# A change to a kernel

A Trainium2 kernel in raw Bass. Each change is traced through the code before it is run; then its result is given, and at the end why.

## The inputs

From the reference program:

~~~python
kernel_name = 'mk_seq_preln_d1_jaxref_r4_f8d974'
~~~

The reference program's inputs, by name, type and shape:

~~~text
L0_attn_x: float32 [4, 1024, 256]
L0_attn_ln_g: float32 [256]
L0_attn_ln_b: float32 [256]
L0_attn_Wq: float32 [256, 1024]
L0_attn_Wk: float32 [256, 1024]
L0_attn_Wv: float32 [256, 1024]
L0_attn_Wo: float32 [1024, 256]
L0_ffn_w1: float32 [1024, 256]
L0_ffn_b1: float32 [1024]
L0_ffn_w2: float32 [256, 1024]
L0_ffn_b2: float32 [256]
~~~

## The kernel

This version passes the check below. Parts that the changes do not touch are left out, as marked.

~~~python
from contextlib import ExitStack
import concourse.bass as bass
from concourse import mybir
P = 128
ALU = mybir.AluOpType
ACT = mybir.ActivationFunctionType
AX = mybir.AxisListType
F32 = mybir.dt.float32
F16 = mybir.dt.float16
BATCH, SEQ, DM = 4, 1024, 256
HEADS, HD, RANK = 16, 64, 8
CHUNK = P
CPB = SEQ // CHUNK
NCH = BATCH * CPB
PAIRS = HEADS // 2
QUADS = 4
KT = DM // P
HALF = HD // 2
FF = 1024
FT = FF // P
BANK = 512
NBANKS = 8
RIDGE, LN_EPS, SCALE, DECAY = 1e-4, 1e-5, 0.125, 0.9
GROUPS = (1, 1) + (2,) * 15
FIRST = tuple(sum(GROUPS[:g]) for g in range(len(GROUPS)))
TURNS = tuple(range(NCH))
BANKS = dict(T=1, KL=1, LG=1, KT=1, KA=1, KB=1, VA=1, VB=1, G=2, FT=2, FB=1, QT=1, SP=1, SX=1, SV=2, S=1, U=2, W=2, Y=2, YT=1, Z=1, ZT=1, BQ=1, BO=1,
             NB=1, AU=1, AT=1, Y3=1, HID=2, OUT=1)
PE_WEIGHT = dict(T=.31, KL=1.72, LG=.55, KT=1.72, KA=1.72, KB=1.72, VA=1.72, VB=1.72, G=1.9, FT=.93, FB=.45, QT=1.25, SP=1.25, SX=1.3, SV=1.46, S=.75, U=1.1,
                 W=1.1, Y=.8, YT=.45, Z=.75, ZT=.5, BQ=1.87, BO=1.87, NB=.57, AU=.95, AT=.95, Y3=.35, HID=1.87, OUT=1.85)
ACT_WEIGHT = dict(T=.95, KL=.65, LG=.35, KC=.65, KT=.65, KA=.65, KB=.65, VA=.65, VB=.65, G=1.35, FT=1.1, FB=.4, QT=.65, SP=.65, SX=2.4, SV=.95, S=.45, U=2.1,
                  W=1.2, Y=.9, YT=1.0, Z=.45, ZT=.55, BQ=.65, BO=.65, NB=.45, Y3=.45, GE0=2.2, GE1=2.2)
DVE_WEIGHT = dict(AU=.75, AT=1.4, X3=.45, Y3=.5, OUT=.95)
POOL_WEIGHT = dict(LO0=1.25, LO1=1.25)
SMALL = ("SP", "SX", "SV", "S", "U", "W", "Y", "YT", "Z", "ZT", "NB", "Y3")
FFN_PIECES = 11
QUERIES_FROM = 16
EARLY = 0
LN_WEIGHT = 1.75
MIX_FROM = 22
ALONE = 2.2
TURNS_AFTER = (5, 6, 7, 8)
LOAD = dict(LC=7.5, LS=7.5, LU=6.0, LF=5.0)
DVE_BEHIND = 1.2
def pivot_weight(t):
    return .65 + .00204 * HALF * (HALF - 1 - t)
def plan():
    order, where, before = [], {}, {}
    held = [None] * NBANKS
    taken = [0] * NBANKS
    free = [0.0] * NBANKS
    now = dict(pe=0.0, act=0.0, dve=5.0, pool=5.0)
# ... lines 53 to 59 left out
    def advance_dve():
        while True:
# ... lines 62 to 75 left out
                    order.append(("MSTORE", b))
                    now["dve"] = max(now["dve"], t) + 8.0
                    spread_at[b] = now["dve"] + 3.0
            for b, t in list(spread_at.items()):
                if t <= now["pe"]:
                    del spread_at[b]
                    order.append(("MI", b))
                    mask_at[b] = now["pe"] + 4.0
            for b, t in list(mask_at.items()):
                if t <= now["pe"]:
                    del mask_at[b]
                    order.append(("MB", b))
                    small_done[b] = now["pe"] + 3.0
            ripe = [s for s in waiting if open_at.get(s, 1e9) <= now["pe"]]
            if ripe and len(staged) < 2:
                s = min(ripe, key=lambda s: s[1] + 1.5 * s[0])
                waiting.remove(s)
                sweep_order.append(s)
                j = len(sweep_order) - 1
# ... lines 95 to 116 left out
    def follows(step, c):
        return dict(T=[("LN", c)], KL=[("T", c)], LG=[("KL", c)], KT=[("T", c)], KA=[("T", c)], KB=[("T", c)], VA=[("T", c)], VB=[("T", c)], G=[("VB", c)], SP=[("LC", c)], SX=[("SP", c)],
                    SV=[("SX", c)], S=[("LS", c)], U=[("S", c)], W=[("U", c // 2), ("LU", c // 2)] if step == "W" else [],
                    Y=[("W", 2 * c + 1)] if step == "Y" else [], YT=[("Y", c)], Z=[("YT", c)], BQ=[("YT", c)], ZT=[("Z", c)], BO=[("ZT", c)],
                    NB=[("LF", c), ("small", TURNS[c] // CPB)] if step == "NB" else [],
                    AU=[("NB", c)], AT=[("AU", c)], Y3=[("X3", c)], HID=[("Y3", c)], OUT=[("LO1", c)]).get(step, [])
    def frees(step, c):
        return dict(LC=[("SP", c - 1), ("SV", c - 2)], SP=[("SX", c - 2)], SX=[("SV", c - 1)], LS=[("U", c - 1)], LU=[("W", 2 * c - 1)],
                    S=[("U", c - 1)], U=[("W", 2 * c - 1)], W=[("Z", c // 2 - 1)], Y=[("YT", c - 1)], YT=[("BQ", c - 1)], Z=[("ZT", c - 1)], ZT=[("BO", c - 1)],
                    NB=[("AU", c - 2)]).get(step, [])
    def ready(step, c):
        return max([0.0] + [at.get(e, 1e9) for e in follows(step, c)] + [0.0 if e in where or e[1] < 0 else 1e9 for e in frees(step, c)])
    def bank(n):
        def key(k):
            t = max(free[k:k + n])
            beside = max(free[k ^ 1], now["pe"]) if n == 1 else 0.0
            return max(t, now["pe"]), -beside, k
        return min(range(0, NBANKS, n), key=key)
    def can_start(step, c):
        n = BANKS[step]
        k = bank(n)
        return max([now["pe"], ready(step, c)] + free[k:k + n])
    def put(step, c):
        order.append((step, c))
        if step in BANKS:
# ... lines 142 to 162 left out
        elif step in ACT_WEIGHT:
# ... lines 164 to 171 left out
        elif step in POOL_WEIGHT:
            now["pool"] = max(now["pool"], at["GE" + step[-1], c]) + POOL_WEIGHT[step]
            at[step, c] = now["pool"] + .1
        elif step in LOAD:
# ... lines 176 to 199 left out
        for step in ("KC", "KT", "VA", "VB", "T", "G") if c < EARLY else ("KA", "KB", "VA", "VB", "T", "G"):
# ... lines 201 to 205 left out
                main.append(turned.pop(0))
    def every(*steps, part=slice(None)):
        return [(step, e) for e in range(NCH // 2)[part] for step in steps]
    schur = [every("LC", "SP", "SX", "SV", part=slice(n, None, 2)) for n in range(2)]
    loads = [every("LS"), every("LU")]
    lead = [(step, 2 * e + n) if step == "W" else (step, e) for e in range(NCH // 2) for step, n in (("S", 0), ("U", 0), ("W", 0), ("W", 1))]
    tail = every("Y", "YT", "Z", "BQ", "ZT", "BO")
    turn = []
    for r in range(-4, turns + 3):
        for step, n in (("LF", r + 4), ("LO1", r - 1), ("AT", r + 1), ("LR", r + 3), ("OUT", r - 2), ("X3", r + 1), ("NB", r + 2),
                        ("HID", r), ("GE0", r), ("AU", r + 2), ("LO0", r), ("Y3", r + 1), ("GE1", r)):
            if 0 <= n < turns:
                turn.append((step, n))
    def settle(stream):
        while stream and stream[0][0] not in BANKS:
            step, c = stream[0]
            if step in ("LC", "LS", "LU"):
                if at.get(("swept", 0 if step == "LC" else 1, c // half_batch), 1e9) > now["pe"]:
                    return
                if ready(step, c) > now["pe"]:
                    return
            elif step == "LF" and ("BO", TURNS[c] // 2) not in where:
                return
            put(*stream.pop(0))
    streams = loads + schur + [main, tail, lead, turn]
    mixed = loads + schur + [tail, lead, main, turn]
    def pause():
        now["pe"] += .25
        advance_dve()
        for b in small_done:
            at["small", b] = small_done[b]
# ... lines 237 to 252 left out
ORDER, SWEEPS, WHERE, BEFORE = plan()
def build(nc, x, ln_g, ln_b, Wq, Wk, Wv, Wo, w1, b1, w2, b2, out):
    x_chunks = x.rearrange("b s d -> (b s) d").rearrange("(c p) d -> p c d", p=P)
    out_chunks = out.rearrange("b s d -> (b s) d").rearrange("(c p) d -> c p d", p=P)
    def scratch(name, shape):
        return nc.dram_tensor(name, shape, F32, kind="Internal").ap()
    res_d = scratch("res_d", [NCH, P, DM])
    gc_d = scratch("gc_d", [P, NCH, PAIRS, 3 * HALF])
    lead_in_d = scratch("lead_in_d", [NCH, HEADS, HALF, HALF])
    lead_d = scratch("lead_d", [BATCH, P, HALF, HD])
    comp_d = scratch("comp_d", [BATCH, P, HALF, HD])
    r_d = scratch("r_d", [NCH, P, PAIRS, HALF])
    sv_d = scratch("sv_d", [NCH, P, PAIRS // 2, 3 * HALF])
    f_d = scratch("f_d", [NCH, P, 2 * DM])
    m_d = scratch("m_d", [NCH, P, HALF])
    minv_d = scratch("minv_d", [BATCH, P, RANK, RANK])
    with ExitStack() as ctx:
        def sb(name, shape, dt=F32):
            return ctx.enter_context(nc.sbuf_tensor(name, shape, dt))
        def sem(name):
            return ctx.enter_context(nc.semaphore(name))
        psum = ctx.enter_context(nc.psum_tensor("psum", [P, NBANKS * BANK], F32))
# ... lines 275 to 302 left out
        gl0 = kv[:, 0].rearrange("p (c n) -> p c n", n=P)
        schur_mem = sb("schur_mem", [P, 4 * PAIRS * 3 * HALF + 2 * PAIRS * HD])
        gct = schur_mem[:, 0:4 * PAIRS * 3 * HALF].rearrange("p (e c h n) -> p e c h n", e=2, c=2, h=PAIRS)
        lp = schur_mem[:, 4 * PAIRS * 3 * HALF:].rearrange("p (c h n) -> p c h n", c=2, h=PAIRS)
        w1n = schur_mem[:, 0:FT * DM].rearrange("p (t d) -> p t d", d=DM)
        w2n = schur_mem[:, FT * DM:FT * DM + KT * FF].rearrange("p (t h) -> p t h", h=FF)
        pt = sb("pt", [P, 2, 2, PAIRS, HALF])
        xg = pt[:].rearrange("p e c h n -> p (e c h n)").rearrange("p (a k d) -> p a k d", a=2, k=2)
        lt = sb("lt", [P, 2, PAIRS, HALF])
        sv = sb("sv", [P, 2, PAIRS // 2, 3 * HALF])
        lps = sb("lps", [P, 2, PAIRS // 2, HD])
        vv = sb("vv", [P, 2, PAIRS // 2, HD])
        rr = sb("rr", [P, 2, PAIRS, HD])
        cu = sb("cu", [P, 2, 2, PAIRS // 2, HD])
        st = sb("st", [P, 2, PAIRS // 2, HALF])
        wmem = sb("wmem", [P, 2 * PAIRS * (2 * HD + HALF)])
        w = wmem[:, 0:2 * PAIRS * (HD + HALF)].rearrange("p (c k n) -> p c k n", c=2, n=HD + HALF)
        wt = wmem[:, 2 * PAIRS * (HD + HALF):].rearrange("p (c k n) -> p c k n", c=2, n=HD)
        wq = wmem[:, 0:KT * HEADS * HD].rearrange("p (t h) -> p t h", t=KT)
        absw = cu[:].rearrange("p u c s n -> p (u c s n)")
        zm = sb("zm", [P, 2, HD + HALF])
        zt = sb("zt", [P, 2 * QUADS * 2 * HALF])
# ... lines 325 to 361 left out
        eyes_placed = sem("eyes_placed")
# ... lines 363 to 377 left out
        sv_stored = sem("sv_stored")
        solve_loaded, sides_loaded = sem("solve_loaded"), sem("sides_loaded")
# ... lines 380 to 395 left out
        def wait(eng, s, value):
            if value > 0:
                eng.wait_ge(s, value)
        def is_filled(step, c):
            k, n = WHERE[step, c]
            return filled[k], n + 1
        def is_drained(step, c):
            k, n = WHERE[step, c]
            return drained[k], n + 1
        def place(step, c):
            k = WHERE[step, c][0]
            return psum[:, BANK * k:BANK * (k + BANKS[step])]
        def fill(step, c):
            return filled[WHERE[step, c][0]]
        def drain(step, c):
            return drained[WHERE[step, c][0]]
        def pieces(t, width):
            return t.rearrange("p (h n) -> p h n", n=width)
        def rows(q):
            return slice(HALF * q, HALF * (q + 1))
        def side(a):
            return slice(HD * a, HD * (a + 1))
        def y2(c, q, n):
            return w[:, c, QUADS * n + q, HD:]
        def z_columns(c, q, n):
            at = HALF * (2 * (QUADS * c + q) + n)
            return zt[:, at:at + HALF]
        HALF_BATCH = CPB // 2
        J = {s: j for j, s in enumerate(SWEEPS)}
        SWEEP_DMAS = (1, 4)
        PIV = 3
        PER_SWEEP = 1 + PIV * (HALF - 1) + 1
        @block.sync
        def _(sp):
# ... lines 430 to 440 left out
            for n in range(2):
                for a in range(2):
                    sp.dma_start(wo[side(a ^ n), n::2], wo_rows[n, a]).then_inc(wo_loaded, 16)
            sp.dma_start(b1c[:], b1.rearrange("(t p) -> p t", p=P), allow_slow_non_contiguous=True).then_inc(b1_loaded, 16)
            sp.dma_start(b2r[:], b2.rearrange("(a d) -> a d", a=1).broadcast_to([P, DM])).then_inc(b2_loaded, 16)
            def load_schur(e):
# ... lines 447 to 454 left out
                if e >= 2:
                    sp.wait_ge(*is_filled("SV", e - 2))
                for i in range(2):
                    sp.dma_start(gct[:, n, i], gc_d[:, c + i]).then_inc(schur_loaded[n], 16)
                if e:
                    sp.wait_ge(*is_filled("SP", e - 1))
                src = lead_d[b].rearrange("(c h a) t n -> a t c h n", c=CPB, a=2)[:, :, c % CPB:c % CPB + 2]
                for a in range(2):
                    sp.dma_start(lp[rows(2 * a)], src[a]).then_inc(schur_loaded[n], 16)
            def load_solve(e):
                b, c = e // HALF_BATCH, 2 * e
                if e == 0:
                    sp.wait_ge(eyes_placed, 4)
                if e % HALF_BATCH == 0:
                    sp.wait_ge(sweep_stored[J[1, b]], 16)
                    sp.wait_ge(sv_stored, 16 * HALF_BATCH * (b + 1))
                if e:
                    sp.wait_ge(*is_filled("U", e - 1))
                for i in range(2):
                    sp.dma_start(lps[:, i], comp_d[b].rearrange("(s c q) t n -> c (q t) s n", c=CPB, q=QUADS)[c % CPB + i]
                                 ).then_inc(solve_loaded, 16)
                    sp.dma_start(vv[:, i], sv_d[c + i][:, :, HALF:]).then_inc(solve_loaded, 16)
            def load_sides(e):
                b, c = e // HALF_BATCH, 2 * e
                if e % HALF_BATCH == 0:
                    for m in range(2):
                        sp.wait_ge(r_stored[m], 16 * HALF_BATCH // 2 * (b + 1))
                if e:
                    sp.wait_ge(*is_filled("W", c - 1))
                for i in range(2):
                    sp.dma_start(rr[:, i, :, 0:HALF], r_d[c + i]).then_inc(sides_loaded, 16)
                src = gc_d[:, c:c + 2].rearrange("r c (s u) n -> u r c s n", u=2)
                for a in range(2):
                    for u in range(2):
                        sp.dma_start(cu[rows(2 * a), u], src[u, rows(2 * a), :, :, HALF:]).then_inc(sides_loaded, 16)
            def load_factors(r):
                c = TURNS[r]
                sp.wait_ge(f_stored, 16 * (c // 2 + 1))
                if r >= 3:
                    sp.wait_ge(*is_filled("AU", r - 3))
                sp.dma_start(fl[:, r % 3], f_d[c]).then_inc(fac_loaded[r % 3], 16)
            def load_residual(r):
                if r == 0:
                    for m in range(2):
                        sp.wait_ge(res_stored[m], 16 * len(GROUPS[m::2]))
                if r >= 2:
                    sp.wait_ge(*is_drained("AT", r - 2))
                sp.dma_start(resl[:, r % 2], res_d[TURNS[r]]).then_inc(res_loaded[r % 2], 16)
            for step, c in ORDER:
# ... lines 504 to 513 left out
                                 ).then_inc(lead_in_stored[c % 2], 16)
                elif step == "LC":
                    load_schur(c)
                elif step == "SX":
                    sp.wait_ge(*is_drained("SX", c))
                    sp.dma_start(r_d[2 * c:2 * c + 2].rearrange("c p h n -> p c h n"), pt[:, c % 2]
                                 ).then_inc(r_stored[c % 2], 16)
                elif step == "SV":
                    sp.wait_ge(*is_drained("SV", c))
                    sp.dma_start(sv_d[2 * c:2 * c + 2].rearrange("c p s n -> p c s n"), sv[:]).then_inc(sv_stored, 16)
                elif step == "LS":
                    load_solve(c)
                elif step == "LU":
                    load_sides(c)
                elif step == "Z":
                    sp.wait_ge(*is_drained("Z", c))
                    sp.dma_start(m_d[2 * c:2 * c + 2].rearrange("c p n -> p c n"), zm[:, :, HD:]).then_inc(ms_stored, 16)
                elif step == "BO":
                    sp.wait_ge(*is_drained("BQ", c))
# ... lines 533 to 550 left out
            for n in range(2):
                sp.wait_ge(out_stored[n], 16 * NCH // 2)
        @block.gpsimd
        def _(pool):
            def load_x(g):
                pool.dma_start(xg[:, g % 2, 0:GROUPS[g]], x_chunks[:, FIRST[g]:FIRST[g] + GROUPS[g]]
                               ).then_inc(x_loaded[g % 2], 16)
# ... lines 558 to 565 left out
            def norm(g):
# ... lines 567 to 581 left out
                if g == 3:
                    nc.gpsimd.memset(rr[:], 0.0).then_inc(cleared, 1)
                if g == 4:
                    nc.gpsimd.memset(lt[:], 0.0).then_inc(cleared, 1)
# ... lines 586 to 588 left out
            def load_sweep(j):
# ... lines 590 to 595 left out
                eye = work[:, j % 2].rearrange("p i n -> p (i n)")[:, HALF::HD + 1]
                nc.gpsimd.memset(eye, 1.0).then_inc(work_cleared, 1)
                if which == 0:
                    for n in range(2):
                        pool.wait_ge(lead_in_stored[n], 16 * CPB // 2 * (b + 1 + max(0, b + 1 - EARLY // CPB)))
                    src = lead_in_d[CPB * b:CPB * (b + 1)].rearrange("c h r n -> (c h) r n")
                    pool.dma_start(buf[:, :, 0:HALF], src).then_inc(sweep_loaded[j], 16)
                else:
                    pool.wait_ge(sv_stored, 16 * HALF_BATCH * (b + 1))
                    for s in range(PAIRS // 2):
                        src = sv_d[CPB * b:CPB * (b + 1), :, s, 0:HALF].rearrange("c (q i) n -> (c q) i n", q=QUADS)
                        pool.dma_start(buf[rows(s), :, 0:HALF], src).then_inc(sweep_loaded[j], 16)
            def store_sweep(j):
                which, b = SWEEPS[j]
                pool.wait_ge(inverted, j + 1)
                pool.dma_start((lead_d, comp_d)[which][b], work[:, j % 2]).then_inc(sweep_stored[j], 16)
            def load_small(b):
                if b:
                    pool.wait_ge(m_inverted, b)
                nc.gpsimd.memset(msw[:, :, RANK:], 0.0).then_inc(m_cleared, 1)
                pool.wait_ge(m_cleared, 2 * b + 1)
                flat = msw[:].rearrange("p i n -> p (i n)")
                nc.gpsimd.memset(flat[:, RANK::2 * RANK + 1], 1.0).then_inc(m_cleared, 1)
                pool.wait_ge(ms_stored, 16 * HALF_BATCH * (b + 1))
                src = m_d[CPB * b:CPB * (b + 1)].rearrange("c (q u i) n -> u (c q) i n", q=QUADS, u=QUADS)
                for u in range(QUADS):
                    pool.dma_start(msw[rows(u), :, 0:RANK], src[u][:, :, RANK * u:RANK * (u + 1)]).then_inc(m_loaded, 16)
            def store_small(b):
                pool.wait_ge(m_inverted, b + 1)
                pool.dma_start(minv_d[b], minv[:]).then_inc(minv_stored, 16)
            def block_small(b):
                if b == 0:
                    pool.wait_ge(own_ready, 1)
                pool.wait_ge(mi_loaded[b], 256)
                if b >= 2:
                    pool.wait_ge(*is_filled("NB", CPB * (b - 1) - 1))
                for u in range(QUADS):
                    nc.gpsimd.tensor_scalar(mblock[:, b % 2, :, RANK * u:RANK * (u + 1)], mi[:, b % 2], own[:, u:u + 1], None, ALU.mult
                                            ).then_inc(m_blocked, 1)
            def biased(r):
                if r == 0:
                    pool.wait_ge(b2_loaded, 16)
                    pool.wait_ge(*is_filled("FB", 0))
                pool.wait_ge(*is_drained("AT", r))
                wait(pool, o_done, r - 3)
                nc.gpsimd.tensor_tensor(x2b[:, r % 4], x2, b2r[:], ALU.add).then_inc(x2b_done, 1)
            def low(r, n):
                if n == 0:
                    pool.wait_ge(high_done, r + 1)
                else:
                    pool.wait_ge(*is_drained("HID", r))
                t = slice(4 * n, 4 * n + 4)
                nc.gpsimd.tensor_tensor(hsplit[:, r % 2, 1, t].rearrange("p t r -> p (t r)"), ht[:, BANK * n:BANK * (n + 1)],
                                        hsplit[:, r % 2, 0, t].rearrange("p t r -> p (t r)"), ALU.subtract
                                        ).then_inc(low_done, 1)
# ... lines 651 to 675 left out
        def _(act):
            def query_weights(n):
                act.wait_ge(*is_filled("QT", n))
                nc.scalar.mul(wqt[:, 2 * n:2 * n + 2].rearrange("p h d -> p (h d)"), place("QT", n), SCALE
                              ).then_inc(drain("QT", n), 1)
            def place_eyes():
                act.wait_ge(eye_ready, 2)
                act.wait_ge(cleared, 2)
                for a in range(2):
                    sl = rows(2 * a + 1)
                    eye = ident[sl, sl].unsqueeze(1).broadcast_to([HALF, 2 * PAIRS, HALF])
                    nc.scalar.copy(rr[sl, :, :, HALF:].rearrange("p a h n -> p (a h) n"), eye).then_inc(eyes_placed, 1)
                    nc.scalar.copy(lt[sl].rearrange("p a h n -> p (a h) n"), eye).then_inc(eyes_placed, 1)
            def weights(n):
                if n == 0:
                    act.wait_ge(ffw_loaded, 32)
                if n < 4:
                    for t in range(2 * n, 2 * n + 2):
                        wait(act, abs_done, t)
                        nc.scalar.activation(absw[:, 0:DM], w1n[:, t], ACT.Abs, accum_out=alpha1[:, t:t + 1]).then_inc(abs_done, 1)
                elif n < 6:
                    t = n - 4
                    act.wait_ge(abs_done, FT + t)
                    nc.scalar.activation(absw, w2n[:, t], ACT.Abs, accum_out=alpha2[:, t:t + 1]
                                         ).then_inc(abs_done, 1)
                elif n < 10:
                    act.wait_ge(abs_done, FT + KT)
                    t = n - 6
                    part = w1n[:, 4 * t:4 * t + 4] if t < 2 else w2n[:, t - 2]
                    nc.scalar.activation(part, part, ACT.Sign).then_inc(sign_done, 1)
                else:
                    nc.scalar.mul(alpha1[:], alpha1[:], 1.0 / DM).then_inc(alpha_done, 1)
                    nc.scalar.mul(alpha2[:], alpha2[:], 1.0 / FF).then_inc(alpha_done, 1)
                    act.wait_ge(alpha_done, 2)
                    for t in range(KT):
                        nc.scalar.activation(diag[:, t], ident[:], ACT.Copy, scale=alpha2[:, t:t + 1]).then_inc(diag_done, 1)
                    nc.scalar.copy(ident16[:], ident[:]).then_inc(eye16_done, 1)
            def normalized(c):
                if c == 0:
                    act.wait_ge(consts_loaded, 32)
                act.wait_ge(*is_filled("T", c))
                for t in range(KT):
                    ins = nc.scalar.activation(xnt[:, c, t], place("T", c)[:, P * t:P * (t + 1)], ACT.Identity,
                                               scale=gain[:, t:t + 1], bias=bias[:, t:t + 1])
                ins.then_inc(drain("T", c), 1)
            def early_keys(c):
                act.wait_ge(*is_filled("KL", c))
                if c >= CPB:
                    act.wait_ge(keys_placed, c - CPB + 1)
                    act.wait_ge(*is_filled("LG", c - CPB))
                nc.scalar.copy(keys[:, c % CPB], place("KL", c)).then_inc(drain("KL", c), 1)
            def early_gram(c):
                act.wait_ge(*is_filled("LG", c))
                if c >= CPB:
                    act.wait_ge(*is_filled("G", CPB - 1))
                nc.scalar.copy(gl0[:, c % CPB], place("LG", c)[:, 0:P]).then_inc(drain("LG", c), 1)
            def by_halves(c):
                return kv[:, 0].rearrange("p (h u e) -> p h u e", u=2, e=HALF)
            def place_keys(c):
                if c % CPB == 0:
                    for n in range(2):
                        act.wait_ge(lead_in_stored[n], 16 * (c + CPB) // 2)
                else:
                    act.wait_ge(*is_filled("G", c - 1))
                act.wait_ge(*is_drained("KL", c))
                nc.scalar.copy(by_halves(c)[:, :, 0], pieces(keys[:, c % CPB], HALF)).then_inc(keys_placed, 1)
            def late_keys(c):
                act.wait_ge(*is_filled("KT", c))
                nc.scalar.copy(by_halves(c)[:, :, 1], pieces(place("KT", c), HALF)).then_inc(drain("KT", c), 1)
            def projected(step, c, n, half):
                act.wait_ge(*is_filled(step, c))
                if c:
                    act.wait_ge(*is_filled("G", c - 1))
                nc.scalar.copy(kv[:, n, BANK * half:BANK * (half + 1)], place(step, c)).then_inc(drain(step, c), 1)
            def gram(c):
                act.wait_ge(*is_filled("G", c))
                wait(act, gc_stored[c % 2], 16 * (c // 2))
                src = pieces(place("G", c), P)
                if c >= EARLY:
                    wait(act, lead_in_stored[c % 2], 16 * EARLY // 2 + 32 * ((c - EARLY) // 2))
                    nc.scalar.copy(gl[:, c % 2], src[:, :, 0:HALF])
                nc.scalar.copy(gc[:, c % 2], src[:, :, HALF:]).then_inc(drain("G", c), 1)
            def signs(n):
                act.wait_ge(*is_filled("FT", n))
                if n < 2:
                    dst = s1t[:, n]
                else:
                    dst = s2t[:, 4 * (n - 2):4 * (n - 1)].rearrange("p t d -> p (t d)")
                nc.scalar.copy(dst, place("FT", n)).then_inc(drain("FT", n), 1)
            def leading_inverse(e):
                act.wait_ge(*is_filled("SP", e))
                if e < 2:
                    act.wait_ge(res_ready, len(GROUPS))
                wait(act, r_stored[e % 2], 16 * (e // 2))
                nc.scalar.copy(pt[:, e % 2].rearrange("p c h n -> p (c h n)"), place("SP", e)).then_inc(drain("SP", e), 1)
            def crosses(e):
                act.wait_ge(*is_filled("SX", e))
                if e:
                    act.wait_ge(*is_filled("SV", e - 1))
                src = place("SX", e)
                for a in range(2):
                    nc.scalar.mul(lt[rows(2 * a)].rearrange("p c h n -> p (c h n)"), src[rows(2 * a)], -1.0)
                for a in range(2):
                    ins = nc.scalar.mul(pt[rows(2 * a + 1), e % 2].rearrange("p c h n -> p (c h n)"), src[rows(2 * a + 1)], -1.0)
                ins.then_inc(drain("SX", e), 1)
            def complements(e):
                act.wait_ge(*is_filled("SV", e))
                wait(act, sv_stored, 16 * e)
                nc.scalar.copy(sv[:].rearrange("p c s n -> p c (s n)"), pieces(place("SV", e), BANK)[:, :, 0:12 * HALF]
                               ).then_inc(drain("SV", e), 1)
            def comp_inverse(e):
                act.wait_ge(*is_filled("S", e))
                if e:
                    act.wait_ge(*is_filled("U", e - 1))
                nc.scalar.copy(st[:].rearrange("p c s n -> p (c s n)"), place("S", e)[:, 0:8 * HALF]
                               ).then_inc(drain("S", e), 1)
            def lower_rows(e):
                act.wait_ge(*is_filled("U", e))
                if e:
                    act.wait_ge(*is_filled("W", 2 * e - 1))
                for a in range(2):
                    sl = rows(2 * a + 1)
                    ins = nc.scalar.copy(cu[sl].rearrange("p u c s n -> p (u c s n)"), place("U", e)[sl])
                ins.then_inc(drain("U", e), 1)
            def solved(c):
                act.wait_ge(*is_filled("W", c))
                if c >= 2:
                    act.wait_ge(*is_filled("Z", c // 2 - 1))
                src = place("W", c).rearrange("p (n t q e) -> p n t q e", n=2, t=2, q=QUADS)
                nc.scalar.copy(w[:, c % 2, :, 0:HD].rearrange("p (n q) e -> p n q e", n=2), src[:, :, 0])
                nc.scalar.copy(wt[:, c % 2].rearrange("p (n q) e -> p n q e", n=2), src[:, :, 1]).then_inc(drain("W", c), 1)
            def basis_rows(e):
                act.wait_ge(*is_filled("Y", e))
                if e:
                    act.wait_ge(*is_filled("YT", e - 1))
                else:
                    act.wait_ge(cleared, 5)
                src = pieces(place("Y", e), BANK)[:, :, 0:4 * HD].rearrange("p b (c n e) -> p c b n e", c=2, n=2)
                for c in range(2):
                    dst = thin[:, c].rearrange("p (n b e) -> p b n e", n=2, b=2)
                    ins = nc.scalar.copy(dst, src[:, c])
                ins.then_inc(drain("Y", e), 1)
            def basis(e):
                act.wait_ge(*is_filled("YT", e))
                if e:
                    act.wait_ge(*is_filled("BQ", e - 1))
                src = place("YT", e).rearrange("p (c n q r) -> p c n q r", c=2, n=2, q=QUADS)[:, :, :, :, 0:RANK]
                for a in range(2):
                    for n in range(2):
                        at = HD + RANK * (2 * n + a)
                        ins = nc.scalar.copy(w[side(a), :, QUADS * n:QUADS * (n + 1), at:at + RANK], src[side(a), :, n])
                ins.then_inc(drain("YT", e), 1)
            def products(e):
                act.wait_ge(*is_filled("Z", e))
                wait(act, ms_stored, 16 * e)
                if e:
                    act.wait_ge(*is_filled("ZT", e - 1))
                nc.scalar.copy(zm[:].rearrange("p c n -> p (c n)"), place("Z", e)[:, 0:2 * (HD + HALF)]).then_inc(drain("Z", e), 1)
            def product_columns(e):
                act.wait_ge(*is_filled("ZT", e))
                if e:
                    act.wait_ge(*is_filled("BO", e - 1))
                src = place("ZT", e)[:, 0:2 * P].rearrange("p (k n a r) -> p k n a r", n=2, a=2, r=RANK)
                dst = zt[:].rearrange("p (k g r) -> p k g r", g=2 * QUADS, r=RANK)
                for a in range(2):
                    ins = nc.scalar.copy(dst[side(a), :, a::6], src[side(a), :, :, a])
                ins.then_inc(drain("ZT", e), 1)
            def factors(step, e, n):
                act.wait_ge(*is_filled(step, e))
                wait(act, f_stored, 16 * e)
                nc.scalar.copy(fac[:, :, DM * n:DM * (n + 1)], pieces(place(step, e), DM)).then_inc(drain(step, e), 1)
            def applied(r):
                act.wait_ge(*is_filled("NB", r))
                if r >= 2:
                    act.wait_ge(*is_filled("AU", r - 2))
                nc.scalar.copy(nb[:, r % 2], place("NB", r)[:, 0:DM]).then_inc(drain("NB", r), 1)
            def turned(r):
                act.wait_ge(*is_filled("Y3", r))
                if r:
                    act.wait_ge(*is_filled("HID", r - 1))
                nc.scalar.copy(y3t[:, 0].rearrange("p t r -> p (t r)"), place("Y3", r)[:, 0:DM]).then_inc(y3_high, 1)
# ... lines 857 to 934 left out
        def _(dve):
            V = nc.vector
            step_of, pivots_made, inverses_made = [0], [0], [0]
            def link(ins):
                step_of[0] += 1
                ins.then_inc(ln_step, 1)
            def settle():
                dve.wait_ge(ln_step, step_of[0])
            def place_own():
                dve.wait_ge(eye_ready, 2)
                V.tensor_reduce(own[:], ident[:].rearrange("p (q u i) -> p u q i", q=QUADS, u=QUADS), AX.XY, ALU.add
                                ).then_inc(own_ready, 1)
# ... lines 947 to 1048 left out
                    V.tensor_copy(new, src).then_inc(drain("AU", r), 1)
# ... lines 1050 to 1059 left out
                V.tensor_tensor(x2, place("AT", r)[:, 0:DM], resl[:, r % 2], ALU.add).then_inc(drain("AT", r), 1)
# ... lines 1061 to 1066 left out
            def third_norm(r):
                dve.wait_ge(rs3_ready, r + 1)
                if r:
                    dve.wait_ge(*is_filled("Y3", r - 1))
                V.tensor_scalar(x3, x2, mv3[:, 0:1], rs3[:], ALU.subtract, ALU.mult).then_inc(x3_ready, 1)
            def turned(r):
                dve.wait_ge(y3_high, r + 1)
                if r:
                    dve.wait_ge(*is_filled("HID", r - 1))
                V.tensor_tensor(y3t[:, 1].rearrange("p t r -> p (t r)"), place("Y3", r)[:, 0:DM],
                                y3t[:, 0].rearrange("p t r -> p (t r)"), ALU.subtract).then_inc(drain("Y3", r), 1)
            def finish(r):
                dve.wait_ge(*is_filled("OUT", r))
                wait(dve, out_stored[r % 2], 16 * (r // 2))
                V.tensor_tensor(yo[:, r % 2], place("OUT", r)[:, 0:DM], alpha2r[:], ALU.mult).then_inc(drain("OUT", r), 1)
                dve.wait_ge(*is_drained("OUT", r))
                dve.wait_ge(x2b_done, r + 1)
                V.tensor_tensor(yo[:, r % 2], yo[:, r % 2], x2b[:, r % 4], ALU.add).then_inc(o_done, 1)
# ... lines 1085 to 1102 left out
        def _(pe):
            mm = nc.tensor.matmul
            def begin(step, c):
                for held, e in BEFORE[step, c]:
                    pe.wait_ge(*is_drained(held, e))
                return place(step, c)
            def transpose_input(c):
                if c == 0:
                    pe.wait_ge(eye_ready, 2)
                dst = begin("T", c)
                pe.wait_ge(hat_done, c + 1)
                for t in range(KT):
                    ins = nc.tensor.transpose(dst[:, P * t:P * (t + 1)], xhat[:, c, P * t:P * (t + 1)], ident[:])
                ins.then_inc(fill("T", c), 1)
            def project(step, c, n, half):
                if c == 0:
                    pe.wait_ge(qkv_loaded[n], 16)
                dst = begin(step, c)
                pe.wait_ge(*is_drained("T", c))
                for t in range(KT):
                    ins = mm(dst[:], xnt[:, c, t], wkv[:, n, t, BANK * half:BANK * (half + 1)], start=t == 0, stop=t == KT - 1)
                ins.then_inc(fill(step, c), 1)
            def turn_query_weights(n):
                if n == 0:
                    pe.wait_ge(qkv_loaded[2], 16)
                dst = begin("QT", n)
                for t in range(KT):
                    nc.tensor.transpose(dst[:, P * t:P * (t + 1)], wq[:, t, 2 * P * n:2 * P * n + P], ident[:])
                    for a in range(2):
                        at, cols = DM + P * t, side(4 * n + 3 - a)
                        ins = mm(dst[side(a), at:at + P], wq[:, t, cols], ident[:], start=True, stop=True)
                ins.then_inc(fill("QT", n), 1)
            def early_keys(step, c, half):
                if c == 0 and half == 0:
                    pe.wait_ge(qkv_loaded[0], 16)
                dst = begin(step, c)
                pe.wait_ge(*is_drained("T", c))
                for t in range(KT):
                    w = wkv[:, 0, t].rearrange("p (h u e) -> p h u e", u=2, e=HALF)[:, :, half]
                    ins = mm(dst[:], xnt[:, c, t], w, start=t == 0, stop=t == KT - 1)
                ins.then_inc(fill(step, c), 1)
            def early_gram(c):
                dst = begin("LG", c)
                pe.wait_ge(*is_drained("KL", c))
                for k in range(QUADS):
                    for q in range(QUADS):
                        k1 = keys[:, c % CPB, HALF * (QUADS * k + q):HALF * (QUADS * k + q + 1)]
                        ins = mm(dst[rows(q), HALF * k:HALF * (k + 1)], k1, k1, start=True, stop=True)
                ins.then_inc(fill("LG", c), 1)
# ... lines 1152 to 1165 left out
            def signs(n):
                dst = begin("FT", n)
                pe.wait_ge(sign_done, 4)
                for t in range(8):
                    if n < 2:
                        src = w1n[:, t, P * n:P * (n + 1)]
                    else:
                        h = 4 * (n - 2) + t // 2
                        src = w2n[:, t % 2, P * h:P * (h + 1)]
                    ins = nc.tensor.transpose(dst[:, P * t:P * (t + 1)], src, ident[:])
                ins.then_inc(fill("FT", n), 1)
            def spread_alpha():
                dst = begin("FB", 0)
                pe.wait_ge(diag_done, 2)
                pe.wait_ge(consts_ready, 2)
                mm(dst[:, 0:DM], ones[:], x2b[:, 0], start=True, stop=True
                   ).then_inc(fill("FB", 0), 1)
            def leading_inverse(e):
                dst = begin("SP", e)
                pe.wait_ge(schur_loaded[e % 2], 64 * (e // 2 + 1))
                for c in range(2):
                    for h in range(PAIRS):
                        at = HALF * (PAIRS * c + h)
                        for a in range(2):
                            sl = rows(2 * a)
                            ins = mm(dst[sl, at:at + HALF], lp[sl, c, h, HALF:], lp[sl, c, h, 0:HALF], start=True, stop=True)
                ins.then_inc(fill("SP", e), 1)
# ... lines 1193 to 1198 left out
                        for turned in range(2):
                            for a in range(2):
                                sl = rows(2 * a)
                                p, b = pt[sl, e % 2, c, h], gct[sl, e % 2, c, h, 0:HALF]
                                ins = mm(dst[rows(2 * a + turned), at:at + HALF], b if turned else p, p if turned else b,
                                         start=True, stop=True)
                ins.then_inc(fill("SX", e), 1)
            def complements(e):
                if e == 0:
                    pe.wait_ge(eyes_placed, 4)
                dst = begin("SV", e)
                pe.wait_ge(*is_drained("SX", e))
                for c in range(2):
                    for h in range(PAIRS):
                        at = BANK * c + 3 * HALF * (h // 2)
                        for a in range(2):
                            ins = mm(dst[rows(2 * a + h % 2), at:at + 3 * HALF], lt[side(a), c, h], gct[side(a), e % 2, c, h],
                                     start=True, stop=True)
                ins.then_inc(fill("SV", e), 1)
            def comp_inverse(e):
                dst = begin("S", e)
                pe.wait_ge(solve_loaded, 64 * (e + 1))
                for c in range(2):
                    for s in range(PAIRS // 2):
                        at = HALF * (PAIRS // 2 * c + s)
                        for q in range(QUADS):
                            sl = rows(q)
                            ins = mm(dst[sl, at:at + HALF], lps[sl, c, s, HALF:], lps[sl, c, s, 0:HALF], start=True, stop=True)
                ins.then_inc(fill("S", e), 1)
            def lower_rows(e):
                dst = begin("U", e)
                pe.wait_ge(*is_drained("S", e))
                for c in range(2):
                    for s in range(PAIRS // 2):
                        for q in range(QUADS):
                            at = BANK * (q % 2) + HD * (PAIRS // 2 * c + s)
                            ins = mm(dst[rows(q | 1), at:at + HD], st[rows(q), c, s], vv[rows(q), c, s], start=True, stop=True)
                ins.then_inc(fill("U", e), 1)
            def solved(c):
                dst = begin("W", c)
                pe.wait_ge(*is_drained("U", c // 2))
                pe.wait_ge(sides_loaded, 96 * (c // 2 + 1))
                for q in range(QUADS):
                    for turned in range(2):
                        for n in range(2):
                            for a in range(2):
                                at = HD * (8 * n + 4 * turned + q)
                                r, u = rr[side(a), c % 2, 2 * q + n], cu[side(a), n, c % 2, q]
                                ins = mm(dst[side(a ^ n), at:at + HD], u if turned else r, r if turned else u,
                                         start=True, stop=True)
                ins.then_inc(fill("W", c), 1)
            def basis_rows(e):
                dst = begin("Y", e)
                pe.wait_ge(*is_drained("W", 2 * e))
                pe.wait_ge(*is_drained("W", 2 * e + 1))
                for c in range(2):
                    for n in range(2):
                        for q in range(QUADS):
                            for b in range(2):
                                o, at = HALF * q, BANK * b + HD * (2 * c + n)
                                ins = mm(dst[o:o + RANK, at:at + HD], w[side(b), c, QUADS * n + q, 0:RANK],
                                         wt[side(b), c, QUADS * n + q], start=True, stop=True)
                ins.then_inc(fill("Y", e), 1)
            def basis(e):
                dst = begin("YT", e)
                pe.wait_ge(*is_drained("Y", e))
                for c in range(2):
                    for n in range(2):
                        at = P * (2 * c + n)
                        ins = nc.tensor.transpose(dst[:, at:at + P], thin[:, c, P * n:P * (n + 1)], ident[:])
                ins.then_inc(fill("YT", e), 1)
            def products(e):
                dst = begin("Z", e)
                pe.wait_ge(*is_drained("YT", e))
                for c in range(2):
                    for n in range(2):
                        for q in range(QUADS):
                            at = (HD + HALF) * c
                            ins = mm(dst[rows(q), at:at + HD + HALF], y2(c, q, n), w[:, c, QUADS * n + q], start=n == 0, stop=n == 1)
                ins.then_inc(fill("Z", e), 1)
            def product_columns(e):
                dst = begin("ZT", e)
                pe.wait_ge(*is_drained("Z", e))
                for c in range(2):
                    for a in range(2):
                        ins = mm(dst[side(a), P * c:P * (c + 1)], zm[:, c, 0:HD], ident[:], start=True, stop=True)
                ins.then_inc(fill("ZT", e), 1)
            def factors(step, e, thin_columns, weights):
                dst = begin(step, e)
                for c in range(2):
                    for n in range(2):
                        for q in range(QUADS):
                            ins = mm(dst[rows(q), DM * c:DM * (c + 1)], thin_columns(c, q, n), weights[:, 2 * q + n],
                                     start=n == 0, stop=n == 1)
                ins.then_inc(fill(step, e), 1)
            def query_factors(e):
                if e == 0:
                    for n in range(4):
                        pe.wait_ge(*is_drained("QT", n))
                pe.wait_ge(*is_drained("YT", e))
                factors("BQ", e, y2, wqt)
            def output_factors(e):
                if e == 0:
                    pe.wait_ge(wo_loaded, 64)
                pe.wait_ge(*is_drained("ZT", e))
                factors("BO", e, z_columns, wo)
            def apply_inverse(r):
                c = TURNS[r]
                b = c // CPB
                dst = begin("NB", r)
                pe.wait_ge(fac_loaded[r % 3], 16 * (r // 3 + 1))
                pe.wait_ge(m_blocked, QUADS * (b + 1))
                for q in range(QUADS):
                    ins = mm(dst[rows(q), 0:DM], mblock[rows(q), b % 2, c % CPB], fl[rows(q), r % 3, DM:], start=True, stop=True)
                ins.then_inc(fill("NB", r), 1)
            def operator(r):
                dst = begin("AU", r)
                pe.wait_ge(*is_drained("NB", r))
                for t in range(KT):
                    ins = mm(dst[:, DM * t:DM * (t + 1)], fl[:, r % 3, P * t:P * (t + 1)], nb[:, r % 2], start=True, stop=True)
                ins.then_inc(fill("AU", r), 1)
            def attend(r):
                dst = begin("AT", r)
                pe.wait_ge(*is_drained("AU", r))
                for t in range(KT):
                    ins = mm(dst[:, 0:DM], xnt[:, TURNS[r], t], state[:, r % 2, DM * t:DM * (t + 1)],
                             start=t == 0, stop=t == KT - 1)
                ins.then_inc(fill("AT", r), 1)
            def turn(r):
                dst = begin("Y3", r)
                pe.wait_ge(x3_ready, r + 1)
                for t in range(KT):
                    ins = nc.tensor.transpose(dst[:, P * t:P * (t + 1)], x3[:, P * t:P * (t + 1)], ident[:])
                ins.then_inc(fill("Y3", r), 1)
            def hidden(r):
                if r == 0:
                    for n in range(4):
                        pe.wait_ge(*is_drained("FT", n))
                dst = begin("HID", r)
                pe.wait_ge(*is_drained("Y3", r))
                for t in range(FT):
                    for k in range(KT):
                        for part in range(2):
                            ins = mm(dst[:, P * t:P * (t + 1)], s1t[:, k, P * t:P * (t + 1)], y3t[:, part, k],
                                     start=k + part == 0, stop=k + part == KT)
                ins.then_inc(fill("HID", r), 1)
            def output(r):
                dst = begin("OUT", r)
                for n in range(2):
                    pe.wait_ge(low_done, 2 * r + n + 1)
                    for t in range(4 * n, 4 * n + 4):
                        for part in range(2):
                            ins = mm(dst[:, 0:DM], hsplit[:, r % 2, part, t], s2t[:, t], start=t + part == 0,
                                     stop=t + part == FT)
                ins.then_inc(fill("OUT", r), 1)
# ... lines 1354 to 1414 left out
_INS = ["L0_attn_x", "L0_attn_ln_g", "L0_attn_ln_b", "L0_attn_Wq", "L0_attn_Wk", "L0_attn_Wv", "L0_attn_Wo",
        "L0_ffn_w1", "L0_ffn_b1", "L0_ffn_w2", "L0_ffn_b2"]
def kernel(**inputs):
# ... lines 1418 to 1423 left out
    for name in _INS:
        a = _np.ascontiguousarray(inputs[name])
        arrays[f"in_{name}_dram"] = a
        args.append(nc.dram_tensor(f"in_{name}_dram", a.shape, _mybir.dt.from_np(a.dtype), kind="ExternalInput").ap())
    args.append(nc.dram_tensor("out_0_dram", (BATCH, SEQ, DM), _mybir.dt.float32, kind="ExternalOutput").ap())
# ... lines 1429 to 1432 left out
~~~

## The check

Each version is built for the chip and then run in the instruction-level simulator with its race detector on. The run must end, and the outputs must be finite and agree with the reference within bounds. A version can fail by a data race, a semaphore race, a deadlock, NaN or inf, wrong values, a read of memory that it has not written, or a refusal by the build. The simulator fills memory that was never written with NaN and refuses most reads of bytes that still belong to an earlier tile.

## Change 1, to the kernel above

~~~diff
--- before.py
+++ after.py
@@ -262,7 +262,7 @@
     lead_d = scratch("lead_d", [BATCH, P, HALF, HD])
     comp_d = scratch("comp_d", [BATCH, P, HALF, HD])
     r_d = scratch("r_d", [NCH, P, PAIRS, HALF])
-    sv_d = scratch("sv_d", [NCH, P, PAIRS // 2, 3 * HALF])
+    sv_d = scratch("sv_d", [NCH, P, PAIRS // 2 * 3 * HALF])
     f_d = scratch("f_d", [NCH, P, 2 * DM])
     m_d = scratch("m_d", [NCH, P, HALF])
     minv_d = scratch("minv_d", [BATCH, P, RANK, RANK])
@@ -309,10 +309,10 @@
         pt = sb("pt", [P, 2, 2, PAIRS, HALF])
         xg = pt[:].rearrange("p e c h n -> p (e c h n)").rearrange("p (a k d) -> p a k d", a=2, k=2)
         lt = sb("lt", [P, 2, PAIRS, HALF])
-        sv = sb("sv", [P, 2, PAIRS // 2, 3 * HALF])
+        sv = sb("sv", [P, 2, PAIRS // 2 * 3 * HALF])
         lps = sb("lps", [P, 2, PAIRS // 2, HD])
         vv = sb("vv", [P, 2, PAIRS // 2, HD])
-        rr = sb("rr", [P, 2, PAIRS, HD])
+        rr = sb("rr", [P, 2, 2, PAIRS, HALF])
         cu = sb("cu", [P, 2, 2, PAIRS // 2, HD])
         st = sb("st", [P, 2, PAIRS // 2, HALF])
         wmem = sb("wmem", [P, 2 * PAIRS * (2 * HD + HALF)])
@@ -464,7 +464,7 @@
             def load_solve(e):
                 b, c = e // HALF_BATCH, 2 * e
                 if e == 0:
-                    sp.wait_ge(eyes_placed, 4)
+                    sp.wait_ge(eyes_placed, 6)
                 if e % HALF_BATCH == 0:
                     sp.wait_ge(sweep_stored[J[1, b]], 16)
                     sp.wait_ge(sv_stored, 16 * HALF_BATCH * (b + 1))
@@ -473,7 +473,7 @@
                 for i in range(2):
                     sp.dma_start(lps[:, i], comp_d[b].rearrange("(s c q) t n -> c (q t) s n", c=CPB, q=QUADS)[c % CPB + i]
                                  ).then_inc(solve_loaded, 16)
-                    sp.dma_start(vv[:, i], sv_d[c + i][:, :, HALF:]).then_inc(solve_loaded, 16)
+                    sp.dma_start(vv[:, i], sv_d[c + i][:, P:].rearrange("p (s n) -> p s n", n=HD)).then_inc(solve_loaded, 16)
             def load_sides(e):
                 b, c = e // HALF_BATCH, 2 * e
                 if e % HALF_BATCH == 0:
@@ -482,7 +482,7 @@
                 if e:
                     sp.wait_ge(*is_filled("W", c - 1))
                 for i in range(2):
-                    sp.dma_start(rr[:, i, :, 0:HALF], r_d[c + i]).then_inc(sides_loaded, 16)
+                    sp.dma_start(rr[:, i, 0], r_d[c + i]).then_inc(sides_loaded, 16)
                 src = gc_d[:, c:c + 2].rearrange("r c (s u) n -> u r c s n", u=2)
                 for a in range(2):
                     for u in range(2):
@@ -520,7 +520,7 @@
                                  ).then_inc(r_stored[c % 2], 16)
                 elif step == "SV":
                     sp.wait_ge(*is_drained("SV", c))
-                    sp.dma_start(sv_d[2 * c:2 * c + 2].rearrange("c p s n -> p c s n"), sv[:]).then_inc(sv_stored, 16)
+                    sp.dma_start(sv_d[2 * c:2 * c + 2].rearrange("c p n -> p c n"), sv[:]).then_inc(sv_stored, 16)
                 elif step == "LS":
                     load_solve(c)
                 elif step == "LU":
@@ -603,7 +603,7 @@
                 else:
                     pool.wait_ge(sv_stored, 16 * HALF_BATCH * (b + 1))
                     for s in range(PAIRS // 2):
-                        src = sv_d[CPB * b:CPB * (b + 1), :, s, 0:HALF].rearrange("c (q i) n -> (c q) i n", q=QUADS)
+                        src = sv_d[CPB * b:CPB * (b + 1), :, HALF * s:HALF * (s + 1)].rearrange("c (q i) n -> (c q) i n", q=QUADS)
                         pool.dma_start(buf[rows(s), :, 0:HALF], src).then_inc(sweep_loaded[j], 16)
             def store_sweep(j):
                 which, b = SWEEPS[j]
@@ -684,7 +684,8 @@
                 for a in range(2):
                     sl = rows(2 * a + 1)
                     eye = ident[sl, sl].unsqueeze(1).broadcast_to([HALF, 2 * PAIRS, HALF])
-                    nc.scalar.copy(rr[sl, :, :, HALF:].rearrange("p a h n -> p (a h) n"), eye).then_inc(eyes_placed, 1)
+                    for i in range(2):
+                        nc.scalar.copy(rr[sl, i, 1], eye[:, 0:PAIRS]).then_inc(eyes_placed, 1)
                     nc.scalar.copy(lt[sl].rearrange("p a h n -> p (a h) n"), eye).then_inc(eyes_placed, 1)
             def weights(n):
                 if n == 0:
@@ -781,8 +782,9 @@
             def complements(e):
                 act.wait_ge(*is_filled("SV", e))
                 wait(act, sv_stored, 16 * e)
-                nc.scalar.copy(sv[:].rearrange("p c s n -> p c (s n)"), pieces(place("SV", e), BANK)[:, :, 0:12 * HALF]
-                               ).then_inc(drain("SV", e), 1)
+                src = pieces(place("SV", e), BANK)[:, :, 0:12 * HALF].rearrange("p c (s n) -> p c s n", n=3 * HALF)
+                nc.scalar.copy(sv[:, :, 0:P].rearrange("p c (s n) -> p c s n", n=HALF), src[:, :, :, 0:HALF])
+                nc.scalar.copy(sv[:, :, P:].rearrange("p c (s n) -> p c s n", n=HD), src[:, :, :, HALF:]).then_inc(drain("SV", e), 1)
             def comp_inverse(e):
                 act.wait_ge(*is_filled("S", e))
                 if e:
@@ -1205,7 +1207,7 @@
                 ins.then_inc(fill("SX", e), 1)
             def complements(e):
                 if e == 0:
-                    pe.wait_ge(eyes_placed, 4)
+                    pe.wait_ge(eyes_placed, 6)
                 dst = begin("SV", e)
                 pe.wait_ge(*is_drained("SX", e))
                 for c in range(2):
@@ -1243,7 +1245,7 @@
                         for n in range(2):
                             for a in range(2):
                                 at = HD * (8 * n + 4 * turned + q)
-                                r, u = rr[side(a), c % 2, 2 * q + n], cu[side(a), n, c % 2, q]
+                                r, u = rr[side(a), c % 2, :, 2 * q + n], cu[side(a), n, c % 2, q]
                                 ins = mm(dst[side(a ^ n), at:at + HD], u if turned else r, r if turned else u,
                                          start=True, stop=True)
                 ins.then_inc(fill("W", c), 1)
~~~

### Trace

**1. The hunks in order.**
- `sv_d` becomes `[NCH, P, 384]`, the same bytes as 4*96.
- `sv` becomes `[P, 2, 384]` and `rr` becomes `[P, 2, 2, 8, 32]`, from `[P, 2, 8, 64]`.
- `load_solve`: the wait on `eyes_placed` goes from 4 to 6, and the `vv` source becomes `sv_d[c + i][:, P:]`.
- `load_sides`: the destination becomes `rr[:, i, 0]`.
- SV store: the rearrange has one dimension fewer.
- `load_sweep`: the source columns become `HALF * s:HALF * (s + 1)`.
- `place_eyes`: two copies into `rr` per `a` instead of one.
- ACT `complements`: two copies out of SV's two banks instead of one.
- PE `complements`: the wait goes from 4 to 6.
- PE `solved`: `r` becomes `rr[side(a), c % 2, :, 2 * q + n]`.

**2. Sizes.** `sv` held 2*4*96 = 768 floats per partition and now holds 2*384 = 768. `rr` held 2*8*64 = 1024 and now holds 2*2*8*32 = 1024. There is no growth.

**3. What `sv` holds after ACT `complements`.** `pieces(place("SV", e), BANK)` is `[128, 2, 512]`. The slice to 384 and the split give `src` `[128, 2, 4, 96]`. The first copy takes `src[..., 0:32]`, `[128, 2, 4, 32]`, into `sv[:, :, 0:128]` split by 32, which is also `[128, 2, 4, 32]`. The second takes `src[..., 32:96]`, `[128, 2, 4, 64]`, into columns 128 to 383 split by 64. The columns 0..127 and 128..383 cover 384 exactly. For s = 0 the lead block is at 0..31 and the tail at 128..191; for s = 3 they are at 96..127 and 320..383. Each operand has a partition dimension and three free ones, as in the printed `basis` copies. ACT may read PSUM and write SBUF.

**4. Is the first copy covered, having no increment?** Only the second carries `.then_inc(drain("SV", e), 1)`. The SP store waits on that, and so does the PE before it reuses the banks. The Trainium skill's PSUM page calls ScalarE's queue strict FIFO, which speaks of the order inside the engine. The kernel has the same shape in `crosses`, `solved` and `gram`: an unmarked copy, then a marked copy on ACT that writes other bytes. Neither new copy reads what the other writes, so no read-after-write exists inside the engine. The increment of a later FIFO instruction stands for the earlier one, as for the first copy to `w` in `solved`, whose result `basis_rows` reads after `is_drained("W", ...)`. The guard `wait(act, sv_stored, 16 * e)` stands before both copies; at e = 0 it is absent, and at e = 1 it needs 16, which is one store. The overwrite is closed by that line.

**5. The store and its two readers.** The store moves `sv[:]` `[128, 2, 384]` to `sv_d[2c:2c+2]` seen as `p c n`, the same shape, with one increment of 16. In `load_solve`, `sv_d[c + i][:, P:]` is `[128, 256]`, split into `[128, 4, 64]`, matching `vv[:, i]`. At s = 2 it reads columns 256..319, where step 3 put tail 2. In `load_sweep`, s = 1 reads columns 32..63, which is lead block 1. The merge `(c q)` needs the c step 128*384 to equal four q steps of 32*384, and it does. The result is `[32, 32, 32]` for `buf[rows(s), :, 0:HALF]`. No old `[:, :, s, ...]` index of `sv_d` remains in the printed lines. Both readers keep `sv_stored, 16 * HALF_BATCH * (b + 1)`.

**6. Count of `eyes_placed`.** For a = 0 there are two `rr` copies (i = 0, 1) and one `lt` copy, 3 increments; a = 1 gives 3 more, total 6. Both printed waiters ask for 6. A value of 6 needs every increment, so no partial set can satisfy it. The wait can be met, since `place_eyes` waits only on `eye_ready` 2 and `cleared` 2, both unchanged.

**7. Shapes in `place_eyes`.** `eye` is `[32, 16, 32]`; `eye[:, 0:PAIRS]` is `[32, 8, 32]` with zero step in the middle. `rr[sl, i, 1]` is `[32, 8, 32]`. Partitions are 32..63 and 96..127, as before. Rows outside `sl` stay zero from `memset(rr[:], 0.0)`, which still covers all 1024 floats.

**8. Is that memset still an allowed operand?** `rr[:]` now has four free dimensions of 2, 2, 8 and 32, all contiguous. The Trainium skill's SBUF page gives an operand one start address, step and count pairs in a 4-D tensor layout, and a separate channel count for partitions. Four free pairs fit that description, and the dimensions could also be folded to one run. Whether the builder folds them is not shown, so some doubt stays.

**9. Sides load.** `rr[:, i, 0]` is `[128, 8, 32]`, 256 contiguous floats at 512*i, matching `r_d[c + i]`. The eyes sit at 512*i + 256..511, so the DMA never touches them. Six DMAs per e remain (two `rr`, four `cu`), giving 96, which is what `sides_loaded, 96 * (c // 2 + 1)` wants. Reuse is held by `is_filled("W", c - 1)` with c = 2e: for e = 1 it is W 1, the last reader of e = 0. First load against the memset: SP's first LS waits for all eyes, which follow `cleared`. The stream list puts `every("LS")` before `every("LU")`, and both pass the same sweep condition, so that edge is as before.

**10. The matmul operand in `solved`.** `rr[side(a), c % 2, :, 2 * q + n]` is `[64, 2, 32]` with steps 256 and 1. Column j < 32 is the loaded block of head 2q+n, and j from 32 to 63 is its eye block. The old row held data, then eye, so the order of 64 columns is unchanged. At c = 0, q = 0, n = 0 the offsets are 0..31 and 256..287; at c = 1, q = 3, n = 1 they are 512+224..255 and 768+224..255, the last float being 1023, inside the row. Partition sets 0..63 and 64..127 come from dim 0 alone.

As moving operand (`turned` 1), this split form against a flat output is written in PE `early_keys`, where `w` is `[128, 16, 32]` and the output `[128, 512]`, but with `EARLY` = 0 the kernel never calls it. As stationary operand (`turned` 0), could a two-level free pattern be refused? It has 64 columns in all, matching the 64 output partitions of `dst[side(a ^ n), ...]`. The SBUF page names step/count pairs for TensorE's stationary operand too, and reports later-dim steps measured on it. The contraction is 64 for both operands. No printed stationary operand has this form, so a builder check remains only a residual risk.

**11. Who orders PE's read of the eyes?** PE's first SV waits for `eyes_placed` 6. SV 0 comes before W 0, because LS needs `sv_stored`, S needs LS, and W needs S and U. In `solved`, `sides_loaded` covers the data half.

**12. Left-out lines.** Parts of `load_schur`, `crosses`, `gram`, `norm` and others are unseen; whether any takes a view of `rr` or `sv` with the old dimensions cannot be told.

**13. Weighing.** Both layouts are permutations carried through every printed writer and reader, and counts and guards match. The riskiest new access is the stationary read `rr[side(a), c % 2, :, 2 * q + n]`; its values are closed by `rr[:, i, 0]` with `sides_loaded` and by `rr[sl, i, 1]` with `eyes_placed` 6. What remains is a build refusal over operand dimensions. The forecast is a pass.

Verdict before the run: it passes the check (chance of passing: 83 in 100).

### Result

The version was refused by the build.

~~~text
AssertionError: matmul: the stationary operand (lhsT) lowers to [[1024, 64], [256, 2], [1, 32]], which must be a [K, M] pattern with exactly one free dimension (got 3 dims including the partition dim); slice or rearrange lhsT so its free dims merge (the compiler back end: "RHS AP can only have one free dimension")
  line 1431, in kernel: build(nc, *args)
  line 1104, in build: @block.tensor
  line 1390, in _: solved(c)
  line 1249, in solved: ins = mm(dst[side(a ^ n), at:at + HD], u if turned else r, r if turned else u,
~~~

## Trying a fix

Step 10 left this open: `rr[side(a), c % 2, :, 2 * q + n]` as lhsT at `turned` 0 lowers to [256, 2], [1, 32], two free dimensions where one is allowed. The repair must feed the data and eye blocks as separate 32-column stationaries to one quadrant each.

~~~diff
--- before.py
+++ after.py
@@ -1247,6 +1247,10 @@
                                 at = HD * (8 * n + 4 * turned + q)
                                 r, u = rr[side(a), c % 2, :, 2 * q + n], cu[side(a), n, c % 2, q]
-                                ins = mm(dst[side(a ^ n), at:at + HD], u if turned else r, r if turned else u,
-                                         start=True, stop=True)
+                                if turned:
+                                    ins = mm(dst[side(a ^ n), at:at + HD], u, r, start=True, stop=True)
+                                else:
+                                    for i in range(2):
+                                        ins = mm(dst[rows(2 * (a ^ n) + i), at:at + HD], r[:, i], u,
+                                                 start=True, stop=True)
                 ins.then_inc(fill("W", c), 1)
             def basis_rows(e):
~~~

Each `r[:, i]` is `[64, 32]` with one free dimension, and its product fills the 32 rows of `dst` that half of the old 64 columns filled. Every bank and quadrant keeps its row tile, and the increment stays on the last matmul. The new risk is the split moving operand at `turned` 1, not yet reached by the build. A pass is likely. Chance of passing: 90 in 100.

The patched version passed the check.

The run confirms that `r[:, i]` is accepted as stationary operand, and `r` as split moving operand, with right values and no race in the simulator; the patched version was not run on a chip. The patch cures the fault for the check and keeps both new layouts. It gives up one thing: `solved` issues 48 matmuls per call instead of 32. The "must" before the patch is too strong: an `rr` that keeps each head's data and eye blocks adjacent, as before the change, also meets the builder's rule.

## Why change 1 failed

The builder's message sets the rule: the free dimensions of a stationary operand must merge into one. Two merge only when the outer step equals the inner run's extent, and a data block and its eye block lie a whole block of eight heads apart. Before the change, `rr[side(a), c % 2, 2 * q + n]` was safe because data and eye were adjacent: 64 contiguous floats under one step and count.

On a chip. The build refuses this version, so no program exists and nothing reaches a chip.

The trace in hindsight. Step 10 reached the right operand and then let it through. It asked whether the stationary operand "could" be refused, and answered with the count of 64 columns, the step/count pairs of the SBUF page and that page's measured stationary reads. Those reads show what the chip does with a later step; they do not lift the builder's separate rule.

The comparison with `early_keys` concerns the moving place, where `w` is the third argument of `mm`; with `EARLY` = 0 that function is never called, but the patched version passes with that form. Step 10 itself noted that no printed stationary operand has the split form: `lp[sl, c, h, HALF:]` and `y2(c, q, n)` each have one free dimension. That called for more than the "residual risk" of step 10 and the forecast of a pass in step 13.

The recounts hold: 6 eye increments in step 6, 96 for `sides_loaded` in step 9, 384 columns of `sv` in step 3. The patched version ran with the changed `sv` path and passed, though no run tested that path alone.

To carry over. When a layout change splits a matmul operand, lower it by hand as step and count pairs for each place it takes: the stationary operand must merge to one free dimension, which a matching column count does not show.
